# A change to a kernel

A Trainium2 kernel in Tile for eight cores. Each change is traced through the code before it is run; then its result is given, and at the end why.

## The inputs

From the reference program:

~~~python
kernel_name = 'mk_macaron_d2_jaxref_r8_9ea596'
~~~

The reference program's inputs, by name, type and shape, before any split over the cores:

~~~text
L0_attn_x: bfloat16 [32, 256, 128]
L0_attn_w_qkv: bfloat16 [384, 128]
L0_attn_w_proj: bfloat16 [128, 128]
L0_attn_b_proj: bfloat16 [128]
L0_ffn_W_r: bfloat16 [128, 128]
L0_ffn_W_k: bfloat16 [128, 128]
L0_ffn_W_v: bfloat16 [128, 128]
L0_ffn_mu_r: bfloat16 [128]
L0_ffn_mu_k: bfloat16 [128]
L1_attn_W_qkv: bfloat16 [128, 3072]
L1_attn_b_qkv: bfloat16 [3072]
L1_attn_W_out: bfloat16 [1024, 128]
L1_attn_b_out: bfloat16 [128]
L1_ffn_weight: bfloat16 [128, 128]
L1_ffn_alpha: bfloat16 [1]
L1_ffn_bias: bfloat16 [128]
~~~

## The kernel

This version passes the check below.

~~~python
import numpy as np
import ml_dtypes
from contextlib import ExitStack
import concourse.bass as bass
import concourse.tile as tile
from concourse import mybir
F32 = mybir.dt.float32
BF16 = mybir.dt.bfloat16
ALU = mybir.AluOpType
ACT = mybir.ActivationFunctionType
AX = mybir.AxisListType
NB = 4
EPS = 1e-5
def input_shard_spec():
    return {"L0_attn_x": (("core_a", "core_b", "hbm"), None, None)}
def _consts():
    ident = np.eye(128, dtype=np.float32)
    pos = np.zeros((256, 64), np.float64)
    div = np.exp(np.arange(0, 64, 2) * -(np.log(10000.0) / 64))
    p = np.arange(256)[:, None]
    pos[:, 0::2] = np.sin(p * div)
    pos[:, 1::2] = np.cos(p * div)
    perm = np.concatenate([np.arange(0, 256, 2), np.arange(1, 256, 2)])
    posT = pos[perm].T.astype(np.float32)
    posT = np.concatenate([posT, posT], 0)
    return ident, posT
def kernel(tc, ins, outs):
    nc = tc.nc
    x_in = ins["L0_attn_x"]
    out = outs[0]
    ident_np, pos_np = _consts()
    ident_d = nc.inline_tensor(ident_np.astype(ml_dtypes.bfloat16), name="c_ident")
    pos_d = nc.inline_tensor(pos_np, name="c_pos")
    with ExitStack() as es:
        cst = es.enter_context(tc.sbuf_pool(name="cst", bufs=1))
        wk = es.enter_context(tc.sbuf_pool(name="wk", bufs=4))
        sm = es.enter_context(tc.sbuf_pool(name="sm", bufs=8))
        pp = es.enter_context(tc.sbuf_pool(name="pp", bufs=10))
        ps = es.enter_context(tc.psum_pool(name="ps", bufs=6))
        pso = es.enter_context(tc.psum_pool(name="pso", bufs=1))
        def pst(shape, dt=F32):
            return ps.tile(shape, dt, tag="g", name="g")
        def ct(shape, dt, name):
            return cst.tile(shape, dt, name=name)
        x = [ct([128, 2, 128], F32, f"x{b}") for b in range(NB)]
        xin = [ct([128, 2, 128], BF16, f"xin{b}") for b in range(NB)]
        ident = ct([128, 128], BF16, "ident")
        mhalf = ct([128, 2], F32, "mhalf")
        nc.gpsimd.memset(mhalf[:], -0.5)
        def load_x(eng, b):
            eng.dma_start(out=xin[b][:], in_=x_in[b].rearrange("(p t) c -> p t c", t=2))
        def load(eng, shape, name, src, dt=BF16):
            t = ct(shape, dt, name)
            eng.dma_start(out=t[:], in_=src)
            return t
        load_x(nc.sync, 0)
        nc.scalar.dma_start(out=ident[:], in_=ident_d[:, :])
        wk_n = load(nc.sync, [128, 128], "wk_n", ins["L0_ffn_W_k"][:, :])
        wr_n = load(nc.scalar, [128, 128], "wr_n", ins["L0_ffn_W_r"][:, :])
        mu = ct([128, 2], BF16, "mu")
        nc.gpsimd.dma_start(out=mu[:, 1:2], in_=ins["L0_ffn_mu_k"][:].rearrange("(c o) -> c o", o=1))
        nc.gpsimd.dma_start(out=mu[:, 0:1], in_=ins["L0_ffn_mu_r"][:].rearrange("(c o) -> c o", o=1))
        load_x(nc.sync, 1)
        wv_n = load(nc.scalar, [128, 128], "wv_n", ins["L0_ffn_W_v"][:, :])
        load_x(nc.sync, 2)
        load_x(nc.sync, 3)
        wqkv0 = load(nc.sync, [128, 3, 128], "wqkv0", ins["L0_attn_w_qkv"][:, :].rearrange("(g h) c -> h g c", g=3))
        wp_n = load(nc.sync, [128, 128], "wp_n", ins["L0_attn_w_proj"][:, :])
        bp_bc = load(nc.sync, [128, 128], "bp_bc", ins["L0_attn_b_proj"][:].partition_broadcast(128))
        tw_n = load(nc.sync, [128, 128], "tw_n", ins["L1_ffn_weight"][:, :])
        al_bc = load(nc.sync, [128, 1], "al_bc", ins["L1_ffn_alpha"][:].partition_broadcast(128))
        fb_bc = load(nc.sync, [128, 128], "fb_bc", ins["L1_ffn_bias"][:].partition_broadcast(128))
        bq_n = load(nc.sync, [24, 128], "bq_n", ins["L1_attn_b_qkv"][:].rearrange("(a p) -> a p", p=128))
        w1 = load(nc.sync, [128, 3072], "w1", ins["L1_attn_W_qkv"][:, :])
        posT = load(nc.sync, [128, 256], "posT", pos_d[:, :], F32)
        wo = load(nc.sync, [128, 8, 128], "wo", ins["L1_attn_W_out"][:, :].rearrange("(a p) e -> p a e", p=128))
        bo_bc = load(nc.sync, [128, 128], "bo_bc", ins["L1_attn_b_out"][:].partition_broadcast(128))
        vt = [ct([128, 2, 16, 65], BF16, f"vt{b}") for b in range(NB)]
        xtz = [ct([128, 2, 130], BF16, f"xtz{b}") for b in range(NB)]
        for b in range(NB):
            nc.gpsimd.memset(xtz[b][:, 1, 0:2], 0.0)
        mine = ct([128, NB, 256], BF16, "mine")
        every = ct([128, 8, NB, 256], BF16, "every")
        rall = ct([128, NB, 4, 2, 4], F32, "rall")
        W = {}
        def transposed(src_ap):
            t = pst([128, 128], BF16)
            nc.tensor.transpose(t[:], src_ap, ident[:])
            return t
        def setup_ffn0():
            omu = ct([128, 4], F32, "omu")
            nc.vector.tensor_copy(out=omu[:, 0:2], in_=mu[:])
            nc.vector.tensor_scalar(out=omu[:, 2:4], in0=mu[:], scalar1=-1.0, scalar2=1.0, op0=ALU.mult, op1=ALU.add)
            for nm, src, j in (("k", wk_n, 1), ("r", wr_n, 0)):
                t = transposed(src[:])
                a, p = ct([128, 128], BF16, f"w{nm}a"), ct([128, 128], BF16, f"w{nm}p")
                nc.vector.tensor_scalar(out=a[:], in0=t[:], scalar1=omu[:, j:j + 1], scalar2=None, op0=ALU.mult)
                nc.vector.tensor_scalar(out=p[:], in0=t[:], scalar1=omu[:, 2 + j:3 + j], scalar2=None, op0=ALU.mult)
                W[nm] = (a, p)
            t = transposed(wv_n[:])
            wvT = ct([128, 128], BF16, "wvT")
            nc.vector.tensor_scalar(out=wvT[:], in0=t[:], scalar1=0.25, scalar2=None, op0=ALU.mult)
            W["v"] = wvT
        def setup_rest():
            t = pst([128, 128])
            nc.tensor.matmul(t[:], lhsT=wqkv0[:, 0, :], rhs=wqkv0[:, 1, :], start=True, stop=True)
            Am = ct([128, 128], BF16, "Am")
            nc.vector.tensor_scalar(out=Am[:], in0=t[:], scalar1=float(1.0 / np.sqrt(np.float32(8))), scalar2=None, op0=ALU.mult)
            t = transposed(wqkv0[:, 2, :])
            wv0T = ct([128, 128], BF16, "wv0T")
            nc.vector.tensor_copy(out=wv0T[:], in_=t[:])
            W["A"], W["v0"] = Am, wv0T
            yield
            wp_perm = ct([128, 2, 64], BF16, "wp_perm")
            nc.vector.tensor_copy(out=wp_perm[:], in_=wp_n[:].rearrange("e (i t) -> e t i", t=2))
            t = transposed(wp_perm[:].rearrange("e t i -> e (t i)"))
            wpT = ct([128, 128], BF16, "wpT")
            nc.vector.tensor_copy(out=wpT[:], in_=t[:])
            W["p"] = wpT
            yield
            ones_f = ct([128, 128], F32, "ones_f")
            nc.gpsimd.memset(ones_f[:], 1.0)
            asum = ct([128, 1], F32, "asum")
            nc.vector.tensor_reduce(out=asum[:], in_=tw_n[:], axis=AX.X, op=ALU.add, apply_absolute_value=True)
            t = pst([128, 1])
            nc.tensor.matmul(t[:], lhsT=ones_f[:], rhs=asum[:], start=True, stop=True)
            dl = ct([128, 2], F32, "dl")
            nc.vector.tensor_scalar(out=dl[:, 0:1], in0=t[:], scalar1=1.0 / 16384.0, scalar2=0.7, op0=ALU.mult, op1=ALU.mult)
            nc.vector.tensor_scalar(out=dl[:, 1:2], in0=dl[:, 0:1], scalar1=-1.0, scalar2=None, op0=ALU.mult)
            yield
            tneg, tter = ct([128, 128], BF16, "tneg"), ct([128, 128], BF16, "tter")
            nc.vector.tensor_scalar(out=tneg[:], in0=tw_n[:], scalar1=dl[:, 1:2], scalar2=None, op0=ALU.is_lt)
            nc.vector.scalar_tensor_tensor(out=tter[:], in0=tw_n[:], scalar=dl[:, 0:1], in1=tneg[:], op0=ALU.is_gt, op1=ALU.subtract)
            t = transposed(tter[:])
            alf = ct([128, 1], F32, "alf")
            nc.vector.tensor_scalar(out=alf[:], in0=al_bc[:], scalar1=0.5, scalar2=None, op0=ALU.mult)
            weT = ct([128, 128], BF16, "weT")
            nc.vector.tensor_scalar(out=weT[:], in0=t[:], scalar1=alf[:], scalar2=None, op0=ALU.mult)
            fbh = ct([128, 128], F32, "fbh")
            nc.vector.tensor_scalar(out=fbh[:], in0=fb_bc[:], scalar1=0.5, scalar2=None, op0=ALU.mult)
            W["e"], W["fb"] = weT, fbh
            yield
            t = pst([128, 24], BF16)
            nc.tensor.transpose(t[:], bq_n[:], ident[0:24, 0:24])
            bqT = ct([128, 24], F32, "bqT")
            nc.vector.tensor_copy(out=bqT[:], in_=t[:])
            posb = ct([128, 8, 256], F32, "posb")
            W["bq"], W["pos"] = bqT, posb
            for b in range(NB):
                nc.gpsimd.memset(vt[b][:, :, :, 64:65], 1.0)
            yield
            for c in range(8):
                nc.gpsimd.tensor_scalar(out=posb[:, c, :], in0=posT[:], scalar1=bqT[:, 8 + c:9 + c], scalar2=None, op0=ALU.add)
                if c % 2:
                    yield
            bvb = ct([128, 8, 128], BF16, "bvb")
            nc.gpsimd.tensor_copy(out=bvb[:], in_=bqT[:, 16:24].unsqueeze(2).to_broadcast([128, 8, 128]))
            yield
            t = pst([128, 128])
            for c in range(8):
                nc.tensor.matmul(t[:], lhsT=bvb[:, c, :], rhs=wo[:, c, :], start=(c == 0), stop=(c == 7))
            cvec = ct([128, 128], F32, "cvec")
            nc.vector.tensor_tensor(out=cvec[:], in0=t[:], in1=bo_bc[:], op=ALU.add)
            W["cv"] = cvec
        def bc2(t):
            return t[:].unsqueeze(1).to_broadcast([128, 2, 128])
        def ln(xb, dest):
            st = sm.tile([128, 2, 6], F32, name="st", tag="st")
            mv = sm.tile([128, 2, 2], F32, name="mv", tag="mv")
            ve = sm.tile([128, 2], F32, name="ve", tag="ve")
            rs = sm.tile([128, 2], F32, name="rs", tag="rs")
            xh = wk.tile([128, 2, 128], BF16, name="xh", tag="xh")
            for t in range(2):
                nc.vector.bn_stats(out=st[:, t, :], in_=xb[:, t, :])
            for t in range(2):
                nc.vector.bn_aggr(out=mv[:, t, :], in_=st[:, t, :])
            nc.vector.tensor_scalar(out=ve[:], in0=mv[:, :, 1], scalar1=EPS, scalar2=None, op0=ALU.add)
            yield
            nc.gpsimd.tensor_tensor(out=rs[:], in0=ve[:], in1=mhalf[:], op=ALU.pow)
            yield
            for t in range(2):
                nc.vector.tensor_scalar(out=xh[:, t, :], in0=xb[:, t, :], scalar1=mv[:, t, 0:1], scalar2=rs[:, t:t + 1],
                                        op0=ALU.subtract, op1=ALU.mult)
            t_ps = pst([128, 2, 128], BF16)
            for t in range(2):
                nc.tensor.transpose(t_ps[:, t, :], xh[:, t, :], ident[:])
            yield
            nc.scalar.copy(out=dest, in_=t_ps[:])
        def ffn0(b):
            xt = xtz[b]
            yield from ln(x[b], xt[:, :, 2:130])
            ev, od, pv = xt[:, 0, 2:130], xt[:, 1, 2:130], xt[:, 1, 1:129]
            k_ps = pst([128, 2, 128])
            (wra, wrp), (wka, wkp), wvT = W["r"], W["k"], W["v"]
            nc.tensor.matmul(k_ps[:, :, :], lhsT=wka[:], rhs=xt[:, :, 2:130], start=True, stop=False)
            nc.tensor.matmul(k_ps[:, 1, :], lhsT=wkp[:], rhs=ev, start=False, stop=False)
            nc.tensor.matmul(k_ps[:, 0, :], lhsT=wkp[:], rhs=pv, start=False, stop=True)
            r_ps = pst([128, 2, 128])
            nc.tensor.matmul(r_ps[:, 0, :], lhsT=ev, rhs=wra[:], start=True, stop=False)
            nc.tensor.matmul(r_ps[:, 0, :], lhsT=pv, rhs=wrp[:], start=False, stop=True)
            nc.tensor.matmul(r_ps[:, 1, :], lhsT=od, rhs=wra[:], start=True, stop=False)
            nc.tensor.matmul(r_ps[:, 1, :], lhsT=ev, rhs=wrp[:], start=False, stop=True)
            yield
            kr = wk.tile([128, 2, 128], BF16, name="kr", tag="kr")
            nc.scalar.activation(out=kr[:], in_=k_ps[:], func=ACT.Relu)
            ka = wk.tile([128, 2, 128], BF16, name="ka", tag="ka")
            nc.vector.tensor_tensor(out=ka[:], in0=kr[:], in1=kr[:], op=ALU.mult)
            th = wk.tile([128, 2, 128], F32, name="th", tag="th")
            nc.scalar.activation(out=th[:], in_=r_ps[:], func=ACT.Tanh, scale=0.5)
            yield
            v_ps = pst([128, 2, 128])
            for t in range(2):
                nc.tensor.matmul(v_ps[:, t, :], lhsT=ka[:, t, :], rhs=wvT[:], start=True, stop=True)
            yield
            tmp = wk.tile([128, 2, 128], F32, name="tmp", tag="tmp")
            nc.vector.scalar_tensor_tensor(out=tmp[:], in0=th[:], scalar=1.0, in1=v_ps[:], op0=ALU.add, op1=ALU.mult)
            nc.vector.tensor_tensor(out=x[b][:], in0=x[b][:], in1=tmp[:], op=ALU.add)
            yield
        def attn0(b):
            xt = wk.tile([128, 2, 128], BF16, name="xt", tag="xt")
            yield from ln(x[b], xt[:])
            xf = xt[:].rearrange("c t p -> c (t p)")
            nc.gpsimd.tensor_tensor(out=x[b][:], in0=x[b][:], in1=bc2(bp_bc), op=ALU.add)
            g_ps = pst([128, 2, 128])
            nc.tensor.matmul(g_ps[:].rearrange("c t p -> c (t p)"), lhsT=W["A"][:], rhs=xf, start=True, stop=True)
            yield
            gt = wk.tile([128, 2, 2, 64], BF16, name="gt", tag="gt")
            nc.vector.tensor_copy(out=gt[:].rearrange("c u t i -> c t u i"), in_=g_ps[:].rearrange("c t (u i) -> c t u i", u=2))
            v_ps = pst([128, 2, 128])
            for t in range(2):
                nc.tensor.matmul(v_ps[:, t, :], lhsT=xt[:, t, :], rhs=W["v0"][:], start=True, stop=True)
            yield
            s_ps = pst([128, 2, 256])
            for u in range(2):
                nc.tensor.matmul(s_ps[:, u, :], lhsT=gt[:, u].rearrange("c t i -> c (t i)"), rhs=xf, start=True, stop=True)
            v0 = wk.tile([128, 2, 128], BF16, name="v0", tag="v0")
            nc.scalar.copy(out=v0[:], in_=v_ps[:])
            yield
            nm = sm.tile([128, 2], F32, name="nm", tag="nm")
            nc.vector.tensor_reduce(out=nm[:], in_=s_ps[:], axis=AX.X, op=ALU.max, negate=True)
            yield
            den = sm.tile([128, 2], F32, name="den", tag="den")
            pr = wk.tile([128, 2, 256], BF16, name="pr", tag="pr")
            for u in range(2):
                nc.scalar.activation(out=pr[:, u, :], in_=s_ps[:, u, :], func=ACT.Exp, bias=nm[:, u:u + 1],
                                     accum_out=den[:, u:u + 1])
            yield
            pt_ps = pst([128, 2, 2, 128], BF16)
            for u in range(2):
                for kc in range(2):
                    nc.tensor.transpose(pt_ps[:, kc, u, :], pr[:, u, kc * 128:(kc + 1) * 128], ident[:])
            yield
            pt = wk.tile([128, 2, 2, 128], BF16, name="pt", tag="pt")
            nc.vector.tensor_copy(out=pt[:], in_=pt_ps[:])
            rd = sm.tile([128, 2], F32, name="rd", tag="rd")
            nc.vector.reciprocal(out=rd[:], in_=den[:])
            yield
            o_ps = pst([128, 2, 128])
            for u in range(2):
                for kc in range(2):
                    nc.tensor.matmul(o_ps[:, u, :], lhsT=pt[:, kc, u, :], rhs=v0[:, kc, :], start=(kc == 0), stop=(kc == 1))
            yield
            on = wk.tile([128, 2, 128], BF16, name="on", tag="on")
            nc.vector.tensor_tensor(out=on[:], in0=o_ps[:], in1=rd[:].unsqueeze(2).to_broadcast([128, 2, 128]), op=ALU.mult)
            yield
            y_ps = pst([128, 2, 128])
            for u in range(2):
                nc.tensor.matmul(y_ps[:, u, :], lhsT=on[:, u, :], rhs=W["p"][:], start=True, stop=True)
            yield
            nc.vector.tensor_tensor(out=x[b][:], in0=y_ps[:], in1=x[b][:], op=ALU.add)
            yield
        def ffn1(b, dest):
            xt = wk.tile([128, 2, 128], BF16, name="xt", tag="xt")
            yield from ln(x[b], xt[:])
            nc.gpsimd.tensor_tensor(out=x[b][:], in0=x[b][:], in1=bc2(W["fb"]), op=ALU.add)
            y_ps = pst([128, 2, 128])
            for t in range(2):
                nc.tensor.matmul(y_ps[:, t, :], lhsT=xt[:, t, :], rhs=W["e"][:], start=True, stop=True)
            yield
            nc.vector.tensor_tensor(out=dest, in0=y_ps[:], in1=x[b][:], op=ALU.add)
            yield
        x1t = {}
        def chain(b):
            yield from ffn0(b)
            yield from attn0(b)
            yield from ffn0(b)
            yield from ffn1(b, x[b][:])
            xt = wk.tile([128, 2, 128], BF16, name="xt1", tag="xt1")
            x1t[b] = xt
            yield from ln(x[b], xt[:])
            nc.gpsimd.tensor_tensor(out=x[b][:], in0=x[b][:], in1=bc2(W["cv"]), op=ALU.add)
        def attn1(b):
            xt = x1t[b]
            xf = xt[:].rearrange("c t p -> c (t p)")
            qT = wk.tile([128, 8, 256], BF16, name="qT", tag="qT", bufs=2)
            kT = wk.tile([128, 8, 256], BF16, name="kT", tag="kT", bufs=2)
            v = vt[b]
            on = wk.tile([128, 2, 1024], BF16, name="on1", tag="on1", bufs=2)
            bqT, posb = W["bq"], W["pos"]
            Ps = {}
            def proj(i):
                q_ps = pst([128, 2, 256])
                for j in range(2):
                    c = 2 * i + j
                    nc.tensor.matmul(q_ps[:, j, :], lhsT=w1[:, c * 128:(c + 1) * 128], rhs=xf, start=True, stop=True)
                nc.vector.tensor_tensor(out=qT[:, 2 * i:2 * i + 2, :], in0=q_ps[:],
                                        in1=bqT[:, 2 * i:2 * i + 2].unsqueeze(2).to_broadcast([128, 2, 256]), op=ALU.add)
                yield
                k_ps = pst([128, 2, 256])
                for j in range(2):
                    c = 2 * i + j
                    nc.tensor.matmul(k_ps[:, j, :], lhsT=w1[:, 1024 + c * 128:1024 + (c + 1) * 128], rhs=xf, start=True, stop=True)
                nc.vector.tensor_tensor(out=kT[:, 2 * i:2 * i + 2, :], in0=k_ps[:], in1=posb[:, 2 * i:2 * i + 2, :], op=ALU.add)
                yield
            def vproj(h8):
                for t in range(2):
                    v_ps = pst([128, 512])
                    nc.tensor.matmul(v_ps[:], lhsT=xt[:, t, :], rhs=w1[:, 2048 + h8 * 512:2048 + (h8 + 1) * 512], start=True, stop=True)
                    nc.scalar.copy(out=v[:, t, h8 * 8:(h8 + 1) * 8, 0:64], in_=v_ps[:].rearrange("p (h d) -> p h d", d=64))
                    yield
            def scores(i):
                P = Ps[i] = []
                for j in range(2):
                    c = 2 * i + j
                    sps = [pst([128, 2, 256]) for _ in range(2)]
                    for kc in range(2):
                        for a in range(2):
                            nc.tensor.matmul(sps[a][:, kc, :], lhsT=kT[a * 64:(a + 1) * 64, c, kc * 128:(kc + 1) * 128],
                                             rhs=qT[a * 64:(a + 1) * 64, c, :], start=True, stop=True)
                    for a in range(2):
                        p_t = pp.tile([128, 2, 256], BF16, name="P", tag="P")
                        nc.scalar.activation(out=p_t[:], in_=sps[a][:], func=ACT.Exp, scale=0.125)
                        P.append(p_t)
                    yield
            def pv(i):
                P = Ps[i]
                o_ps = pso.tile([128, 2, 512], F32, name="o", tag="o")
                for t in range(2):
                    for h in range(4):
                        for kc in range(2):
                            nc.tensor.matmul(o_ps[:, t, h * 65:(h + 1) * 65], lhsT=P[h][:, kc, t * 128:(t + 1) * 128],
                                             rhs=v[:, kc, i * 4 + h, :], start=(kc == 0), stop=(kc == 1))
                ov = o_ps[:, :, 0:260].rearrange("p t (h d) -> p t h d", d=65)
                rc = rall[:, b, i]
                nc.vector.reciprocal(out=rc, in_=ov[:, :, :, 64])
                nc.vector.tensor_tensor(out=on[:, :, i * 256:(i + 1) * 256].rearrange("p t (h d) -> p t h d", d=64),
                                        in0=ov[:, :, :, 0:64], in1=rc.unsqueeze(3).to_broadcast([128, 2, 4, 64]), op=ALU.mult)
                yield
            for step in (proj(0), vproj(0), proj(1), scores(0), proj(2), scores(1), vproj(1), pv(0), proj(3), scores(2), pv(1),
                         scores(3), pv(2), pv(3)):
                yield from step
            y_ps = pst([128, 2, 128])
            for t in range(2):
                ot_ps = pst([128, 8, 128], BF16)
                for c in range(8):
                    nc.tensor.transpose(ot_ps[:, c, :], on[:, t, c * 128:(c + 1) * 128], ident[:])
                ot = wk.tile([128, 8, 128], BF16, name="ot", tag="ot", bufs=2)
                nc.vector.tensor_copy(out=ot[:], in_=ot_ps[:])
                for c in range(8):
                    nc.tensor.matmul(y_ps[:, t, :], lhsT=ot[:, c, :], rhs=wo[:, c, :], start=(c == 0), stop=(c == 7))
                yield
            nc.vector.tensor_tensor(out=x[b][:], in0=y_ps[:], in1=x[b][:], op=ALU.add)
            yield
        def finish(b):
            yield from ffn1(b, mine[:, b, :].rearrange("p (t c) -> p t c", t=2))
        def run(gens):
            gens = list(gens)
            while gens:
                for g in list(gens):
                    if next(g, StopIteration) is StopIteration:
                        gens.remove(g)
        def seq(*gs):
            for g in gs:
                yield from g
        def wait(n, g):
            for _ in range(n):
                yield
            yield from g
        for b in range(NB):
            nc.gpsimd.tensor_copy(out=x[b][:], in_=xin[b][:])
            if b == 0:
                setup_ffn0()
        def whole(b):
            yield from chain(b)
            yield from attn1(b)
            yield from finish(b)
        OFF = [0,2,20,22]
        run([whole(0), setup_rest()] + [wait(OFF[b], whole(b)) for b in range(1, NB)])
        with tc.collective(replica_groups=[list(range(8))], shared_outs=[every[:]], sems=1) as cc:
            (recv,) = cc.sems
            cc.remote_dma_broadcast_einops(every[:], mine[:], remote_sem=recv, repeat="R p b f -> S p R b f")
            cc.wait_inc(recv, 16, acquire=[every[:]])
        nc.sync.dma_start(out=out[:, :, :].rearrange("(r b) (p t) c -> p r b (t c)", r=8, t=2), in_=every[:])
~~~

## The check

Each version is built for the chip and then run in the instruction-level simulator with its race detector on. The run must end, and the outputs must be finite and agree with the reference within bounds. A version can fail by a data race, a semaphore race, a deadlock, NaN or inf, wrong values, a read of memory that it has not written, or a refusal by the build. The simulator fills memory that was never written with NaN and refuses most reads of bytes that still belong to an earlier tile. Tile gives a tile its slot at its first write; tiles of one tag take their slots in the order in which the code first writes them, while other ready work may be reordered; a deadlock over slots is found when the kernel is built.

## Change 1, to the kernel above

~~~diff
--- before.py
+++ after.py
@@ -36,10 +36,15 @@
         wk = es.enter_context(tc.sbuf_pool(name="wk", bufs=4))
         sm = es.enter_context(tc.sbuf_pool(name="sm", bufs=8))
         pp = es.enter_context(tc.sbuf_pool(name="pp", bufs=10))
-        ps = es.enter_context(tc.psum_pool(name="ps", bufs=6))
-        pso = es.enter_context(tc.psum_pool(name="pso", bufs=1))
+        psa = es.enter_context(tc.psum_pool(name="psa", bufs=4))
+        psc = es.enter_context(tc.psum_pool(name="psc", bufs=2))
+        pso = es.enter_context(tc.psum_pool(name="pso", bufs=2))
         def pst(shape, dt=F32):
-            return ps.tile(shape, dt, tag="g", name="g")
+            return psa.tile(shape, dt, tag="a", name="a")
+        def pc(b, shape, dt=F32):
+            if b == 0:
+                return pst(shape, dt)
+            return psc.tile(shape, dt, tag="c", name="c")
         def ct(shape, dt, name):
             return cst.tile(shape, dt, name=name)
         x = [ct([128, 2, 128], F32, f"x{b}") for b in range(NB)]
@@ -60,27 +65,28 @@
         mu = ct([128, 2], BF16, "mu")
         nc.gpsimd.dma_start(out=mu[:, 1:2], in_=ins["L0_ffn_mu_k"][:].rearrange("(c o) -> c o", o=1))
         nc.gpsimd.dma_start(out=mu[:, 0:1], in_=ins["L0_ffn_mu_r"][:].rearrange("(c o) -> c o", o=1))
+        wv_n = load(nc.scalar, [128, 128], "wv_n", ins["L0_ffn_W_v"][:, :])
         load_x(nc.sync, 1)
-        wv_n = load(nc.scalar, [128, 128], "wv_n", ins["L0_ffn_W_v"][:, :])
+        wqkv0 = load(nc.sync, [128, 3, 128], "wqkv0", ins["L0_attn_w_qkv"][:, :].rearrange("(g h) c -> h g c", g=3))
+        bq_n = load(nc.sync, [24, 128], "bq_n", ins["L1_attn_b_qkv"][:].rearrange("(a p) -> a p", p=128))
+        wp_n = load(nc.sync, [128, 128], "wp_n", ins["L0_attn_w_proj"][:, :])
+        tw_n = load(nc.sync, [128, 128], "tw_n", ins["L1_ffn_weight"][:, :])
+        bp_bc = load(nc.sync, [128, 128], "bp_bc", ins["L0_attn_b_proj"][:].partition_broadcast(128))
+        posT = load(nc.sync, [128, 256], "posT", pos_d[:, :], F32)
+        al_bc = load(nc.sync, [128, 1], "al_bc", ins["L1_ffn_alpha"][:].partition_broadcast(128))
+        fb_bc = load(nc.sync, [128, 128], "fb_bc", ins["L1_ffn_bias"][:].partition_broadcast(128))
         load_x(nc.sync, 2)
         load_x(nc.sync, 3)
-        wqkv0 = load(nc.sync, [128, 3, 128], "wqkv0", ins["L0_attn_w_qkv"][:, :].rearrange("(g h) c -> h g c", g=3))
-        wp_n = load(nc.sync, [128, 128], "wp_n", ins["L0_attn_w_proj"][:, :])
-        bp_bc = load(nc.sync, [128, 128], "bp_bc", ins["L0_attn_b_proj"][:].partition_broadcast(128))
-        tw_n = load(nc.sync, [128, 128], "tw_n", ins["L1_ffn_weight"][:, :])
-        al_bc = load(nc.sync, [128, 1], "al_bc", ins["L1_ffn_alpha"][:].partition_broadcast(128))
-        fb_bc = load(nc.sync, [128, 128], "fb_bc", ins["L1_ffn_bias"][:].partition_broadcast(128))
-        bq_n = load(nc.sync, [24, 128], "bq_n", ins["L1_attn_b_qkv"][:].rearrange("(a p) -> a p", p=128))
         w1 = load(nc.sync, [128, 3072], "w1", ins["L1_attn_W_qkv"][:, :])
-        posT = load(nc.sync, [128, 256], "posT", pos_d[:, :], F32)
         wo = load(nc.sync, [128, 8, 128], "wo", ins["L1_attn_W_out"][:, :].rearrange("(a p) e -> p a e", p=128))
         bo_bc = load(nc.sync, [128, 128], "bo_bc", ins["L1_attn_b_out"][:].partition_broadcast(128))
         vt = [ct([128, 2, 16, 65], BF16, f"vt{b}") for b in range(NB)]
         xtz = [ct([128, 2, 130], BF16, f"xtz{b}") for b in range(NB)]
         for b in range(NB):
             nc.gpsimd.memset(xtz[b][:, 1, 0:2], 0.0)
-        mine = ct([128, NB, 256], BF16, "mine")
-        every = ct([128, 8, NB, 256], BF16, "every")
+        mine = [ct([128, 256], BF16, f"mine{b}") for b in range(NB)]
+        every = [ct([128, 8, 256], BF16, f"every{b}") for b in range(NB)]
+        x2 = [ct([128, 2, 128], F32, f"xx{b}") for b in range(NB)]
         rall = ct([128, NB, 4, 2, 4], F32, "rall")
         W = {}
         def transposed(src_ap):
@@ -150,87 +156,85 @@
                 nc.gpsimd.memset(vt[b][:, :, :, 64:65], 1.0)
             yield
             for c in range(8):
-                nc.gpsimd.tensor_scalar(out=posb[:, c, :], in0=posT[:], scalar1=bqT[:, 8 + c:9 + c], scalar2=None, op0=ALU.add)
+                nc.scalar.activation(out=posb[:, c, :], in_=posT[:], func=ACT.Identity, bias=bqT[:, 8 + c:9 + c])
                 if c % 2:
                     yield
-            bvb = ct([128, 8, 128], BF16, "bvb")
-            nc.gpsimd.tensor_copy(out=bvb[:], in_=bqT[:, 16:24].unsqueeze(2).to_broadcast([128, 8, 128]))
+            bvb = ct([128, 8], BF16, "bvb")
+            nc.vector.tensor_copy(out=bvb[:], in_=bqT[:, 16:24])
             yield
             t = pst([128, 128])
             for c in range(8):
-                nc.tensor.matmul(t[:], lhsT=bvb[:, c, :], rhs=wo[:, c, :], start=(c == 0), stop=(c == 7))
+                nc.tensor.matmul(t[:], lhsT=bvb[:, c:c + 1].to_broadcast([128, 128]), rhs=wo[:, c, :], start=(c == 0), stop=(c == 7))
             cvec = ct([128, 128], F32, "cvec")
             nc.vector.tensor_tensor(out=cvec[:], in0=t[:], in1=bo_bc[:], op=ALU.add)
             W["cv"] = cvec
         def bc2(t):
             return t[:].unsqueeze(1).to_broadcast([128, 2, 128])
-        def ln(xb, dest):
+        def ln(b, xb, dest):
             st = sm.tile([128, 2, 6], F32, name="st", tag="st")
             mv = sm.tile([128, 2, 2], F32, name="mv", tag="mv")
-            ve = sm.tile([128, 2], F32, name="ve", tag="ve")
             rs = sm.tile([128, 2], F32, name="rs", tag="rs")
             xh = wk.tile([128, 2, 128], BF16, name="xh", tag="xh")
             for t in range(2):
                 nc.vector.bn_stats(out=st[:, t, :], in_=xb[:, t, :])
             for t in range(2):
                 nc.vector.bn_aggr(out=mv[:, t, :], in_=st[:, t, :])
-            nc.vector.tensor_scalar(out=ve[:], in0=mv[:, :, 1], scalar1=EPS, scalar2=None, op0=ALU.add)
-            yield
-            nc.gpsimd.tensor_tensor(out=rs[:], in0=ve[:], in1=mhalf[:], op=ALU.pow)
+            yield
+            nc.gpsimd.scalar_tensor_tensor(out=rs[:], in0=mv[:, :, 1], scalar=EPS, in1=mhalf[:], op0=ALU.add, op1=ALU.pow)
             yield
             for t in range(2):
                 nc.vector.tensor_scalar(out=xh[:, t, :], in0=xb[:, t, :], scalar1=mv[:, t, 0:1], scalar2=rs[:, t:t + 1],
                                         op0=ALU.subtract, op1=ALU.mult)
-            t_ps = pst([128, 2, 128], BF16)
+            t_ps = pc(b, [128, 2, 128], BF16)
             for t in range(2):
                 nc.tensor.transpose(t_ps[:, t, :], xh[:, t, :], ident[:])
             yield
             nc.scalar.copy(out=dest, in_=t_ps[:])
-        def ffn0(b):
+        def ffn0(b, src):
             xt = xtz[b]
-            yield from ln(x[b], xt[:, :, 2:130])
+            yield from ln(b, src, xt[:, :, 2:130])
             ev, od, pv = xt[:, 0, 2:130], xt[:, 1, 2:130], xt[:, 1, 1:129]
-            k_ps = pst([128, 2, 128])
+            kr_ps = pc(b, [128, 2, 2, 128])
+            k_ps, r_ps = kr_ps[:, 0], kr_ps[:, 1]
             (wra, wrp), (wka, wkp), wvT = W["r"], W["k"], W["v"]
             nc.tensor.matmul(k_ps[:, :, :], lhsT=wka[:], rhs=xt[:, :, 2:130], start=True, stop=False)
             nc.tensor.matmul(k_ps[:, 1, :], lhsT=wkp[:], rhs=ev, start=False, stop=False)
             nc.tensor.matmul(k_ps[:, 0, :], lhsT=wkp[:], rhs=pv, start=False, stop=True)
-            r_ps = pst([128, 2, 128])
             nc.tensor.matmul(r_ps[:, 0, :], lhsT=ev, rhs=wra[:], start=True, stop=False)
             nc.tensor.matmul(r_ps[:, 0, :], lhsT=pv, rhs=wrp[:], start=False, stop=True)
             nc.tensor.matmul(r_ps[:, 1, :], lhsT=od, rhs=wra[:], start=True, stop=False)
             nc.tensor.matmul(r_ps[:, 1, :], lhsT=ev, rhs=wrp[:], start=False, stop=True)
             yield
             kr = wk.tile([128, 2, 128], BF16, name="kr", tag="kr")
-            nc.scalar.activation(out=kr[:], in_=k_ps[:], func=ACT.Relu)
+            nc.scalar.activation(out=kr[:], in_=k_ps, func=ACT.Relu)
             ka = wk.tile([128, 2, 128], BF16, name="ka", tag="ka")
             nc.vector.tensor_tensor(out=ka[:], in0=kr[:], in1=kr[:], op=ALU.mult)
             th = wk.tile([128, 2, 128], F32, name="th", tag="th")
-            nc.scalar.activation(out=th[:], in_=r_ps[:], func=ACT.Tanh, scale=0.5)
-            yield
-            v_ps = pst([128, 2, 128])
+            nc.scalar.activation(out=th[:], in_=r_ps, func=ACT.Tanh, scale=0.5)
+            yield
+            v_ps = pc(b, [128, 2, 128])
             for t in range(2):
                 nc.tensor.matmul(v_ps[:, t, :], lhsT=ka[:, t, :], rhs=wvT[:], start=True, stop=True)
             yield
             tmp = wk.tile([128, 2, 128], F32, name="tmp", tag="tmp")
             nc.vector.scalar_tensor_tensor(out=tmp[:], in0=th[:], scalar=1.0, in1=v_ps[:], op0=ALU.add, op1=ALU.mult)
-            nc.vector.tensor_tensor(out=x[b][:], in0=x[b][:], in1=tmp[:], op=ALU.add)
+            nc.gpsimd.tensor_tensor(out=x[b][:], in0=src[:], in1=tmp[:], op=ALU.add)
             yield
         def attn0(b):
             xt = wk.tile([128, 2, 128], BF16, name="xt", tag="xt")
-            yield from ln(x[b], xt[:])
+            yield from ln(b, x[b], xt[:])
             xf = xt[:].rearrange("c t p -> c (t p)")
             nc.gpsimd.tensor_tensor(out=x[b][:], in0=x[b][:], in1=bc2(bp_bc), op=ALU.add)
-            g_ps = pst([128, 2, 128])
+            g_ps = pc(b, [128, 2, 128])
             nc.tensor.matmul(g_ps[:].rearrange("c t p -> c (t p)"), lhsT=W["A"][:], rhs=xf, start=True, stop=True)
             yield
             gt = wk.tile([128, 2, 2, 64], BF16, name="gt", tag="gt")
-            nc.vector.tensor_copy(out=gt[:].rearrange("c u t i -> c t u i"), in_=g_ps[:].rearrange("c t (u i) -> c t u i", u=2))
-            v_ps = pst([128, 2, 128])
+            nc.scalar.copy(out=gt[:].rearrange("c u t i -> c t u i"), in_=g_ps[:].rearrange("c t (u i) -> c t u i", u=2))
+            v_ps = pc(b, [128, 2, 128])
             for t in range(2):
                 nc.tensor.matmul(v_ps[:, t, :], lhsT=xt[:, t, :], rhs=W["v0"][:], start=True, stop=True)
             yield
-            s_ps = pst([128, 2, 256])
+            s_ps = pc(b, [128, 2, 256])
             for u in range(2):
                 nc.tensor.matmul(s_ps[:, u, :], lhsT=gt[:, u].rearrange("c t i -> c (t i)"), rhs=xf, start=True, stop=True)
             v0 = wk.tile([128, 2, 128], BF16, name="v0", tag="v0")
@@ -245,7 +249,7 @@
                 nc.scalar.activation(out=pr[:, u, :], in_=s_ps[:, u, :], func=ACT.Exp, bias=nm[:, u:u + 1],
                                      accum_out=den[:, u:u + 1])
             yield
-            pt_ps = pst([128, 2, 2, 128], BF16)
+            pt_ps = pc(b, [128, 2, 2, 128], BF16)
             for u in range(2):
                 for kc in range(2):
                     nc.tensor.transpose(pt_ps[:, kc, u, :], pr[:, u, kc * 128:(kc + 1) * 128], ident[:])
@@ -255,7 +259,7 @@
             rd = sm.tile([128, 2], F32, name="rd", tag="rd")
             nc.vector.reciprocal(out=rd[:], in_=den[:])
             yield
-            o_ps = pst([128, 2, 128])
+            o_ps = pc(b, [128, 2, 128])
             for u in range(2):
                 for kc in range(2):
                     nc.tensor.matmul(o_ps[:, u, :], lhsT=pt[:, kc, u, :], rhs=v0[:, kc, :], start=(kc == 0), stop=(kc == 1))
@@ -263,31 +267,31 @@
             on = wk.tile([128, 2, 128], BF16, name="on", tag="on")
             nc.vector.tensor_tensor(out=on[:], in0=o_ps[:], in1=rd[:].unsqueeze(2).to_broadcast([128, 2, 128]), op=ALU.mult)
             yield
-            y_ps = pst([128, 2, 128])
+            y_ps = pc(b, [128, 2, 128])
             for u in range(2):
                 nc.tensor.matmul(y_ps[:, u, :], lhsT=on[:, u, :], rhs=W["p"][:], start=True, stop=True)
             yield
             nc.vector.tensor_tensor(out=x[b][:], in0=y_ps[:], in1=x[b][:], op=ALU.add)
             yield
-        def ffn1(b, dest):
+        def ffn1(b, src, dest):
             xt = wk.tile([128, 2, 128], BF16, name="xt", tag="xt")
-            yield from ln(x[b], xt[:])
-            nc.gpsimd.tensor_tensor(out=x[b][:], in0=x[b][:], in1=bc2(W["fb"]), op=ALU.add)
-            y_ps = pst([128, 2, 128])
+            yield from ln(b, src, xt[:])
+            nc.gpsimd.tensor_tensor(out=src[:], in0=src[:], in1=bc2(W["fb"]), op=ALU.add)
+            y_ps = pc(b, [128, 2, 128])
             for t in range(2):
                 nc.tensor.matmul(y_ps[:, t, :], lhsT=xt[:, t, :], rhs=W["e"][:], start=True, stop=True)
             yield
-            nc.vector.tensor_tensor(out=dest, in0=y_ps[:], in1=x[b][:], op=ALU.add)
+            nc.vector.tensor_tensor(out=dest, in0=y_ps[:], in1=src[:], op=ALU.add)
             yield
         x1t = {}
         def chain(b):
-            yield from ffn0(b)
+            yield from ffn0(b, xin[b])
             yield from attn0(b)
-            yield from ffn0(b)
-            yield from ffn1(b, x[b][:])
+            yield from ffn0(b, x[b])
+            yield from ffn1(b, x[b], x[b][:])
             xt = wk.tile([128, 2, 128], BF16, name="xt1", tag="xt1")
             x1t[b] = xt
-            yield from ln(x[b], xt[:])
+            yield from ln(b, x[b], xt[:])
             nc.gpsimd.tensor_tensor(out=x[b][:], in0=x[b][:], in1=bc2(W["cv"]), op=ALU.add)
         def attn1(b):
             xt = x1t[b]
@@ -303,8 +307,9 @@
                 for j in range(2):
                     c = 2 * i + j
                     nc.tensor.matmul(q_ps[:, j, :], lhsT=w1[:, c * 128:(c + 1) * 128], rhs=xf, start=True, stop=True)
-                nc.vector.tensor_tensor(out=qT[:, 2 * i:2 * i + 2, :], in0=q_ps[:],
-                                        in1=bqT[:, 2 * i:2 * i + 2].unsqueeze(2).to_broadcast([128, 2, 256]), op=ALU.add)
+                for j in range(2):
+                    c = 2 * i + j
+                    nc.scalar.activation(out=qT[:, c, :], in_=q_ps[:, j, :], func=ACT.Identity, bias=bqT[:, c:c + 1])
                 yield
                 k_ps = pst([128, 2, 256])
                 for j in range(2):
@@ -334,18 +339,17 @@
                     yield
             def pv(i):
                 P = Ps[i]
-                o_ps = pso.tile([128, 2, 512], F32, name="o", tag="o")
                 for t in range(2):
+                    o_ps = pso.tile([128, 4, 65], F32, name="o", tag="o")
                     for h in range(4):
                         for kc in range(2):
-                            nc.tensor.matmul(o_ps[:, t, h * 65:(h + 1) * 65], lhsT=P[h][:, kc, t * 128:(t + 1) * 128],
+                            nc.tensor.matmul(o_ps[:, h, :], lhsT=P[h][:, kc, t * 128:(t + 1) * 128],
                                              rhs=v[:, kc, i * 4 + h, :], start=(kc == 0), stop=(kc == 1))
-                ov = o_ps[:, :, 0:260].rearrange("p t (h d) -> p t h d", d=65)
-                rc = rall[:, b, i]
-                nc.vector.reciprocal(out=rc, in_=ov[:, :, :, 64])
-                nc.vector.tensor_tensor(out=on[:, :, i * 256:(i + 1) * 256].rearrange("p t (h d) -> p t h d", d=64),
-                                        in0=ov[:, :, :, 0:64], in1=rc.unsqueeze(3).to_broadcast([128, 2, 4, 64]), op=ALU.mult)
-                yield
+                    rc = rall[:, b, i, t]
+                    nc.vector.reciprocal(out=rc, in_=o_ps[:, :, 64])
+                    nc.vector.tensor_tensor(out=on[:, t, i * 256:(i + 1) * 256].rearrange("p (h d) -> p h d", d=64),
+                                            in0=o_ps[:, :, 0:64], in1=rc.unsqueeze(2).to_broadcast([128, 4, 64]), op=ALU.mult)
+                    yield
             for step in (proj(0), vproj(0), proj(1), scores(0), proj(2), scores(1), vproj(1), pv(0), proj(3), scores(2), pv(1),
                          scores(3), pv(2), pv(3)):
                 yield from step
@@ -359,10 +363,14 @@
                 for c in range(8):
                     nc.tensor.matmul(y_ps[:, t, :], lhsT=ot[:, c, :], rhs=wo[:, c, :], start=(c == 0), stop=(c == 7))
                 yield
-            nc.vector.tensor_tensor(out=x[b][:], in0=y_ps[:], in1=x[b][:], op=ALU.add)
+            nc.vector.tensor_tensor(out=x2[b][:], in0=y_ps[:], in1=x[b][:], op=ALU.add)
             yield
         def finish(b):
-            yield from ffn1(b, mine[:, b, :].rearrange("p (t c) -> p t c", t=2))
+            yield from ffn1(b, x2[b], mine[b][:].rearrange("p (t c) -> p t c", t=2))
+            cc.remote_dma_broadcast_einops(every[b][:], mine[b][:], remote_sem=cc.sems[b], repeat="R p f -> S p R f")
+            cc.wait_inc(cc.sems[b], 16, acquire=[every[b][:]])
+            nc.sync.dma_start(out=out[:, :, :].rearrange("(r b) (p t) c -> b p r (t c)", r=8, t=2)[b], in_=every[b][:])
+            yield
         def run(gens):
             gens = list(gens)
             while gens:
@@ -376,18 +384,11 @@
             for _ in range(n):
                 yield
             yield from g
-        for b in range(NB):
-            nc.gpsimd.tensor_copy(out=x[b][:], in_=xin[b][:])
-            if b == 0:
-                setup_ffn0()
         def whole(b):
             yield from chain(b)
             yield from attn1(b)
             yield from finish(b)
         OFF = [0,2,20,22]
-        run([whole(0), setup_rest()] + [wait(OFF[b], whole(b)) for b in range(1, NB)])
-        with tc.collective(replica_groups=[list(range(8))], shared_outs=[every[:]], sems=1) as cc:
-            (recv,) = cc.sems
-            cc.remote_dma_broadcast_einops(every[:], mine[:], remote_sem=recv, repeat="R p b f -> S p R b f")
-            cc.wait_inc(recv, 16, acquire=[every[:]])
-        nc.sync.dma_start(out=out[:, :, :].rearrange("(r b) (p t) c -> p r b (t c)", r=8, t=2), in_=every[:])
+        setup_ffn0()
+        with tc.collective(replica_groups=[list(range(8))], shared_outs=[e[:] for e in every], sems=NB) as cc:
+            run([whole(0), setup_rest()] + [wait(OFF[b], whole(b)) for b in range(1, NB)])
~~~

### Trace

1. The diff, in order.
- Pools: tag "g" with 6 banks and `pso` with one two-bank tile become `psa` 4, `psc` 2, `pso` 2. `pc(b, ...)` sends b=0 to `psa` and b>=1 to `psc`.
- Loads reordered. `mine`, `every` split per b; `x2` added.
- `posb` moves to ACT. `bvb` shrinks to [128, 8], broadcast as `lhsT`.
- `ln` takes `b`; add and pow fuse into a GpSimd `scalar_tensor_tensor`.
- `ffn0(b, src)` reads `xin` the first time; `k_ps` and `r_ps` share one tile; the residual add moves to GpSimd.
- `gt` and `qT` evacuations move to ACT. `ffn1` takes `src`.
- `pv` makes one `o_ps` per t and yields twice.
- `finish` broadcasts, waits and stores per b; `run` sits inside the collective with 4 semaphores.

2. Banks. 4+2+2 = 8. The largest tiles, [128,2,256] F32 and [128,2,2,128] F32 among them, are 2048 bytes; `o_ps` is 4·65·4 = 1040 bytes. Each fits one bank, so PSUM fits exactly.

3. Does sharing one bank in `kr_ps` damage an accumulation? The k group starts over both halves, adds into [1], then into [0]. Only afterwards does `r_ps[:, 0, :]` start, add, and then `r_ps[:, 1, :]` start and add. The Trainium skill's PSUM page says a start clears the bits of the whole bank and leaves data; every group has made its last add before the next start, and matmuls complete in order. In `o_ps`, each h finishes kc=1 before the next h starts. Reads by ACT share a tile with the PE writes, so tile dependencies order them. Closed.

4. Operands. GpSimd gets `rs`, `mv`, `mhalf`, `x`, `src`, `tmp`, `x2`, all SBUF; no PSUM operand. `scalar_tensor_tensor` on VectorE keeps one PSUM input (`v_ps`). ACT reads `g_ps` with a plain copy, and `q_ps` and `posT` with a [128,1] fp32 bias. The fused op computes (var+EPS)^(-0.5), the same value as before. Whether GpSimd accepts `scalar_tensor_tensor` with pow is not stated; `tensor_tensor` with pow is in the passing code on that engine. This remains a residual doubt. The stationary operand with column step 0 lies inside the step range named for fast weight load, and gives lhsT[k,m]=bvb[k,c] as the old copies did.

5. First writers. `x[b]` no longer has the initial copy. `ffn0(b, xin[b])` reads only `xin` through `ln` and `in0=src[:]`, then writes all of `x[b]`; `attn0` reads it later. `x2[b]` is written whole from `y_ps` and `x[b]` before `finish`. `setup_ffn0()` fills W before `run`. `setup_rest` reaches `W["cv"]` on its trip 10, while b=0 needs it at about trip 36. `rall[:, b, i, t]` is [128,4], written before its broadcast read. Closed.

6. `psc` with three chains on 2 banks: can a release need a later tile of the tag? `t_ps` is freed by a copy, `kr_ps` by Relu and Tanh, `v_ps` by `tmp` or the v0 copy, `g_ps` by `gt`, `s_ps` by max and Exp, `pt_ps`, `o_ps`, `y_ps` by one evacuation each. None waits on a later `psc` tile. The `wk` tags used in `chain` have 4 slots for 4 chains, one live tile per chain. No cycle.

7. `psa` with `P` (10 slots). Trips of attn1 for b=0: q0 0, k0 1, v 2-3, q1 4, k1 5, s0 6-7, q2 8, k2 9, s1 10-11, v 12-13, pv0 14-15, q3 16, k3 17, s2 18-19, pv1 20-21, s3 22-23, pv2 24-25, pv3 26-27. b=1 runs 2 later.
At b=0 trip 11, live P is 4 (b0 s0) + 4 (b1 s0) + 2 = 10, so both score tiles of s1 j=1 hold; at trip 12 b=1's s1 j=0 holds two more: all 4 banks. The release comes from b=0's pv0, which uses `pso` and `v` heads 0-3. Does it depend on the blocked second vproj(1) copy? That one writes heads 8-15, disjoint ranges. So pv0 is ready work that can go ahead, and it frees four P. Closed given the stated reordering.

8. Does the longer `pv` make a cycle through `qT` and `kT` (`bufs=2`)? b=2 lags 20. It writes its q0 at b=0's trip 20, before b=0's s3 at 22-23, which last read the old `qT` and `kT`. Tiles of `psa` in order from there: Q (b2 q0), A,B (b1 s2 j=1), K (b2 k0), C,D (b0 s3 j=0), V (b2), Q3 (b3 q0), E,F (b0 s3 j=1).
Q and K stay until E and F have been multiplied. Q, A, B, K fill the four banks. A, B wait for P: live are b1 s1 4, b0 s2 4, b1 s2 2. b=1's pv1 needs only `pso` and existing P, so it runs and frees 4; A, B drain.
C, D take those banks and the last two P. V drains to `vt`. Q3 then holds a third bank, waiting on b=1's `qT`. One bank is left: E gets it.

9. Can E and F pass through one bank? The order written is E kc0, F kc0, E kc1, F kc1. F's first write lacks a bank, but E kc1 is ready and no first write. E's Exp needs P; b=0's pv2 has its s2 inputs and releases 4. E drains, F takes the bank, its multiplications end the use of b=0's `qT` and `kT`, and Q and K drain. b=3's K3 comes after F in order. Then Q3 and K3 wait for b=1's s3 with two banks free. No cycle, with a margin of one bank.

10. `on1` for b=2 is first written at b=0 trip 34; b=0's last transposes are at 29. `y_ps` and one `ot_ps` per t need 2 banks. Closed.

11. Collective. Each b has its own semaphore, its own `mine` and `every`. All 8 cores send b before waiting on b with 16, the same count one broadcast used, so increments of different b cannot meet one wait. `mine[b]` is not written after; the store reads `every[b]` after `acquire`. The view "b p r (t c)" indexed by b gives [128,8,256], matching. All cores run the same program, and no send reads a tile that a broadcast fills, so no cross-core cycle shows. How the context treats compute inside it is not in the printed lines.

12. Weighing. SBUF growth is small. The riskiest new access is F's first write into the one `psa` bank left at b=0's trip 23; E kc1 and pv2 being ready work close it. Residual doubts are the GpSimd fused pow and the scheduler under that tight margin. The forecast is a pass.

Verdict before the run: it passes the check (chance of passing: 66 in 100).

### Result

The version was refused by the build.

~~~text
ValueError: I-225: Engine Pool is invalid for TensorScalarPtr instruction. Must be DVE. A scalar_tensor_tensor runs only on the Vector engine (DVE), and the compiler refuses the program. Use nc.vector.scalar_tensor_tensor
~~~

## Trying a fix

The message names engine Pool and a TensorScalarPtr instruction, and says that a scalar_tensor_tensor runs only on the Vector engine. The kernel has one such call on `nc.gpsimd`: the line of `ln` that change 1 wrote to merge the add of `EPS` and the power with `mhalf`. Step 4 left this engine choice as a doubt, which the build now settles. The other scalar_tensor_tensor calls, for `tter` and `tmp`, are on `nc.vector`. The message objects to the engine, not to `ALU.pow`. A repair has to give `rs` the same value through accepted forms. The Vector add into `ve` and the GpSimd `tensor_tensor` power both stand in the passing kernel; moving the merged call to Vector would instead rest on a power untried there.

~~~diff
--- before.py
+++ after.py
@@ -174,4 +174,5 @@
             st = sm.tile([128, 2, 6], F32, name="st", tag="st")
             mv = sm.tile([128, 2, 2], F32, name="mv", tag="mv")
+            ve = sm.tile([128, 2], F32, name="ve", tag="ve")
             rs = sm.tile([128, 2], F32, name="rs", tag="rs")
             xh = wk.tile([128, 2, 128], BF16, name="xh", tag="xh")
@@ -180,6 +181,7 @@
             for t in range(2):
                 nc.vector.bn_aggr(out=mv[:, t, :], in_=st[:, t, :])
-            yield
-            nc.gpsimd.scalar_tensor_tensor(out=rs[:], in0=mv[:, :, 1], scalar=EPS, in1=mhalf[:], op0=ALU.add, op1=ALU.pow)
+            nc.vector.tensor_scalar(out=ve[:], in0=mv[:, :, 1], scalar1=EPS, scalar2=None, op0=ALU.add)
+            yield
+            nc.gpsimd.tensor_tensor(out=rs[:], in0=ve[:], in1=mhalf[:], op=ALU.pow)
             yield
             for t in range(2):
~~~

No scalar_tensor_tensor is left on GpSimd, and both restored instructions were accepted in the passing kernel. `ve` has 8 slots of 32 bytes per partition and is written whole before the power reads it, so neither space nor order is at risk. The refusal may have hidden a later fault: the tight `psa` slot order of steps 7 to 9, the column step of 0 in `bvb`, or compute placed inside the collective. These keep the chance moderate. Chance of passing: 69 in 100.

The patched version passed the check.

The run confirms that the refusal is gone and that the later faults the forecast feared did not show in the check; the patched version was not run on a chip. The patch cures the fault and adds no order beyond the passing kernel's own. It gives up only the fusion in `ln`: the add of `EPS` is again a separate Vector instruction. No other printed place needs mending.

## Why change 1 failed

The deciding rule comes from the build's message: the kind of instruction binds the engine, whatever ALU operations it carries. Before the change, `ln` kept the steps apart: `nc.vector.tensor_scalar` wrote `ve`, and `nc.gpsimd.tensor_tensor` raised it to `mhalf`, so no instruction of the refused kind was issued on GpSimd. Slots, banks and semaphores play no part in the refusal.

On a chip. The build refuses this version, so no program exists and nothing reaches a chip.

The trace in hindsight. Step 4 went wrong. It met the deciding line and wrote "Whether GpSimd accepts `scalar_tensor_tensor` with pow is not stated", then left it as "a residual doubt", noting that `tensor_tensor` with pow passes there. That is a different instruction, so its acceptance proves nothing, and step 12 still called F's first write "the riskiest new access". The message's rule was not printed beforehand. The code gave a warning: the passing kernel used two instructions, and every other `scalar_tensor_tensor` was on `nc.vector`.

Step 8's "before b=0's s3" is right as the order in which the code issues the work. On the engines the first write of b=2's `qT`, `nc.scalar.activation(out=qT[:, c, :], ...)`, needs the old slot released, so it must wait until b=0's scores end, as steps 8 and 9 go on to assume. The patched version passed, so no deadlock over slots was found in it.

One other slip: step 11's "All 8 cores send b before waiting" treats `cc.wait_inc` as a halt; by default it only announces the count, and the later `every[b]` read waits. The total of 16 was right.

To carry over. When a change fuses two instructions into a `scalar_tensor_tensor` on `nc.gpsimd`, check that very instruction against that engine. A passing `tensor_tensor` with the same ALU operation does not answer it.
